# A change to a kernel

A Trainium2 kernel in raw Bass. Each change is traced through the code before it is run; then its result is given, and at the end why.

## The inputs

The reference program's inputs, by name, type and shape:

~~~text
L0_attn_a_x: float32 [4, 512, 128]
L0_attn_a_w_attn: float32 [128, 384]
L0_attn_a_w_proj: float32 [128, 128]
L0_attn_a_decay_raw: float32 [16]
L0_attn_b_xw: float32 [128]
L0_attn_b_rW: float32 [128, 128]
L0_attn_b_kW: float32 [128, 128]
L0_attn_b_vW: float32 [128, 128]
L0_attn_b_gW: float32 [128, 128]
L0_attn_b_r_la: float32 [64, 128]
L0_attn_b_r_lb: float32 [128, 64]
L0_attn_b_r_ll: float32 [128]
L0_attn_b_k_la: float32 [64, 128]
L0_attn_b_k_lb: float32 [128, 64]
L0_attn_b_k_ll: float32 [128]
L0_attn_b_v_la: float32 [64, 128]
L0_attn_b_v_lb: float32 [128, 64]
L0_attn_b_v_ll: float32 [128]
L0_attn_b_g_la: float32 [64, 128]
L0_attn_b_g_lb: float32 [128, 64]
L0_attn_b_g_ll: float32 [128]
L0_attn_b_d_la: float32 [64, 128]
L0_attn_b_d_lb: float32 [128, 64]
L0_attn_b_d_ll: float32 [128]
L0_attn_b_ln_w: float32 [8]
L0_attn_b_ln_b: float32 [8]
L0_attn_b_oW: float32 [128, 128]
L0_attn_b_init_state: float32 [16, 8, 8]
L0_attn_b_u: float32 [128]
L0_ffn_ln_g: float32 [128]
L0_ffn_ln_b: float32 [128]
L0_ffn_Wr: float32 [128, 7]
L0_ffn_W1: float32 [7, 128, 512]
L0_ffn_W3: float32 [7, 128, 512]
L0_ffn_W2: float32 [7, 512, 128]
L0_ffn_W1s: float32 [128, 512]
L0_ffn_W3s: float32 [128, 512]
L0_ffn_W2s: float32 [512, 128]
L1_attn_a_Wq: float32 [128, 1024]
L1_attn_a_Wkv: float32 [128, 128]
L1_attn_a_Wo: float32 [1024, 128]
L1_attn_b_w_qkv: float32 [128, 512]
L1_attn_b_b_qkv: float32 [512]
L1_attn_b_w_g: float32 [128, 256]
L1_attn_b_b_g: float32 [256]
L1_attn_b_w_p: float32 [256, 128]
L1_attn_b_b_p: float32 [128]
L1_ffn_gate_w: float32 [8, 128]
L1_ffn_w_gate: float32 [8, 128, 176]
L1_ffn_w_up: float32 [8, 128, 176]
L1_ffn_w_down: float32 [8, 176, 128]
L1_ffn_sw_gate: float32 [128, 176]
L1_ffn_sw_up: float32 [128, 176]
L1_ffn_sw_down: float32 [176, 128]
L1_ffn_shared_gate_w: float32 [1, 128]
~~~

## The kernel

This version passes the check below. Parts that the changes do not touch are left out, as marked.

~~~python
from contextlib import ExitStack
import concourse.bass as bass
from concourse import mybir
F32 = mybir.dt.float32
BF16 = mybir.dt.bfloat16
U32 = mybir.dt.uint32
ALU = mybir.AluOpType
ACT = mybir.ActivationFunctionType
AX = mybir.AxisListType
P = 128
B, T = 4, 512
TPB = T // P
NT = B * TPB
# ... lines 14 to 17 left out
W_HEADS, W_HD, LORA = 16, 8, 64
FF0_EXPERTS, FF0_DIM = 7, 512
ABSENT = 1e6
FF0_CAPACITY = -(-5 * (B * T // 2) * 2 // (4 * FF0_EXPERTS))
M_HEADS, M_HD = 16, 64
FF1_EXPERTS, FF1_DIM = 8, 176
OUT_PIECES = NT * P * 2 // 1024
R_HEADS, R_DK, R_DV = 8, 16, 32
MASKED = -1e30
POOL_TILES = 1
class Room:
    def __init__(self, nc, ctx):
        self.nc, self.ctx = nc, ctx
    def sb(self, name, shape, dt=F32):
        return self.ctx.enter_context(self.nc.sbuf_tensor(name, shape, dt, allow_name_mangling=True))
    def ps(self, name, shape, dt=F32):
        return self.ctx.enter_context(self.nc.psum_tensor(name, shape, dt, allow_name_mangling=True))
class Signal:
    def __init__(self, nc, ctx, name, lead=LEAD):
        self.sem = ctx.enter_context(nc.semaphore(name))
        self.lead = self.base = lead
    def at(self, n):
        return self.base + n
# ... lines 41 to 46 left out
    def link(self, ins):
        self.n += 1
        ins.then_inc(self.own_count.sem, 1)
        n = self.n if self.turn is None else self.turn * self.per + self.n
        self.engine.wait_ge(self.own_count.sem, self.own_count.base + n)
# ... lines 52 to 67 left out
def norm_transpose(nc, S, X, xnT, ident, twice=False, gain=None, shift=None, xn=None):
    rounds = 2 if twice else 1
    with ExitStack() as ctx:
        room = Room(nc, ctx)
# ... lines 72 to 74 left out
        ve, sd, rs = room.sb("ve", [P, B, TPB]), room.sb("sd", [P, B, TPB]), room.sb("rs", [P, B, TPB])
        tp = room.ps("tp", [P, B, T], F32)
# ... lines 77 to 87 left out
        def _(dve):
            own = Steps(dve, S["dve"])
            for r in range(rounds):
# ... lines 91 to 93 left out
                for step in range(B + 1):
                    b, done = step, step - 1
# ... lines 96 to 146 left out
def project_add(nc, S, X, Y, W, ident, KT, bias_row=None, ones_row=None):
    with ExitStack() as ctx:
        room = Room(nc, ctx)
        yT = room.sb("yT", [P, 2, KT * P], F32)
        tp = room.ps("tp", [P, 2, max(KT * P, 512)], F32)
        op = room.ps("op", [P, 2, 512], F32)
        turned, copied, ready, added = S["turned"], S["copied"], S["pready"], S["padded"]
# ... lines 154 to 197 left out
def route(nc, S, xnT, Wr, E, extra, capacity, gateT, C):
    EX = E + 1
    with ExitStack() as ctx:
        room = Room(nc, ctx)
# ... lines 202 to 211 left out
        lp = room.ps("lp", [P, 512], F32)
# ... lines 213 to 246 left out
        def _(dve):
            own = Steps(dve, S["dve"])
            link = own.link
            def bc(a, w=8):
                return a.unsqueeze(2).broadcast_to([P, a.shape[1], w])
# ... lines 252 to 298 left out
def experts(nc, S, X, xnT, gateT, sel, Wg, Wu, Wd, FT, ident, loaded, loaded_at):
    with ExitStack() as ctx:
        room = Room(nc, ctx)
        sg = room.sb("sg", [P, 2, T], F32)
        su = room.sb("su", [P, 2, T], F32)
        hid = room.sb("hid", [P, 2, T], F32)
# ... lines 305 to 308 left out
        po = room.ps("po", [P, T], F32)
        py = room.ps("py", [P, T], F32)
        proj, silu, hidden, down, copied, turned, added = (
# ... lines 312 to 349 left out
        def _(act):
            nc.scalar.preload_act_table(ACT.Silu)
            with act.Fori(0, B) as c:
                for f in range(FT):
                    act.wait_ge(proj.sem, proj.at(c * FT + f + 1))
                    nc.scalar.activation(sg[:, f % 2, :], pa[:, f % 2, :], ACT.Silu).then_inc(silu.sem, 1)
                act.wait_ge(down.sem, down.at(c * FT + FT))
                act.wait_ge(turned.sem, turned.at(c))
                nc.scalar.activation(oT[:, :], po[:, :], ACT.Copy).then_inc(copied.sem, 1)
        @block.vector
        def _(dve):
            own = Steps(dve, S["dve"])
            def add(c):
                dve.wait_ge(turned.sem, turned.at(c + 1))
                xs = X[:, bass.ds(c * TPB, TPB), :].rearrange("p n d -> p (n d)")
                nc.vector.tensor_tensor(xs, xs, py[:, :], ALU.add).then_inc(added.sem, 1)
# ... lines 366 to 384 left out
    for s in (copied, turned, added):
# ... lines 386 to 394 stand in the diff
    with ExitStack() as ctx:
        room = Room(nc, ctx)
        lg, l2, cand = room.sb("lg", [P, NT, 8]), room.sb("l2", [P, NT, 8]), room.sb("cand", [P, NT, 8])
        m1, v1, v2, ex = room.sb("m1", [P, NT]), room.sb("v1", [P, NT]), room.sb("v2", [P, NT]), room.sb("ex", [P, NT])
        ob = room.sb("ob", [P, PAIRS_, 8], BF16)
# ... lines 400 to 416 stand in the diff
            S[k] for k in ("have", "expd", "chosen", "counted", "m_spread", "m_inverted", "m_known", "m_targets"))
        turned, entered, proj, silu, opened, shared_hidden, hidden, down, taken = (
            S["m_" + k] for k in ("turned", "entered", "proj", "silu", "opened", "shared_hidden", "hidden", "down", "taken"))
        fetched = [S[f"m_fetched{e}"] for e in range(E)]
# ... lines 421 to 427 left out
        def _(sp):
# ... lines 429 to 435 left out
            for b in range(B):
                sp.dma_start(back[:, :, b * TPB:(b + 1) * TPB, :], rows[:, :, b * TPB:(b + 1) * TPB, :]).then_inc(returned[b].sem, 16)
        @block.gpsimd
        def _(pool):
            def multiply(j, f):
# ... lines 441 to 444 left out
                nc.gpsimd.tensor_tensor(hid[:, j % 2, f, :], sg[:, u % 2, :], su[:, u % 2, :], ALU.mult).then_inc(shared_hidden.sem, 1)
# ... lines 446 to 450 left out
            def put(j, e):
                pool.wait_ge(taken.sem, taken.at(j + 1))
# ... lines 453 to 474 left out
        def _(pe):
            def turn(e):
                pe.wait_ge(fetched[e].sem, fetched[e].at(48))
                if e:
                    pe.wait_ge(entered.sem, entered.at(e))
# ... lines 480 to 486 stand in the diff
                u = j * FT + f
                if 2 <= u < SHARED + 2:
                    pe.wait_ge(opened.sem, opened.at(u - 1))
                elif u >= 2:
# ... lines 491 to 496 left out
                nc.tensor.matmul(pu[:, u % 2, 0:width[kind]], Wu[:, at:at + P], x, start=True, stop=True).then_inc(proj.sem, 1)
            def down_products(j):
                kind, i = jobs[j]
                if kind == "shared":
                    pe.wait_ge(shared_hidden.sem, shared_hidden.at((j + 1) * FT))
                else:
# ... lines 503 to 513 stand in the diff
                pe.wait_ge(chosen.sem, chosen.at(1))
                flat = ob[:, :, :].rearrange("p n e -> p (n e)")
                nc.tensor.matmul(tp[:, 0:PAIRS_ * 8], C["upto"][:, :], flat, start=True, stop=True)
                nc.tensor.matmul(tp[:, PAIRS_ * 8:2 * PAIRS_ * 8], C["ones"][:, :], flat, start=True, stop=True).then_inc(counted.sem, 1)
            def invert(piece):
                pe.wait_ge(spread.sem, spread.at(piece + 1))
                for m in range(piece * PIECE, (piece + 1) * PIECE):
                    ins = nc.tensor.matmul(inverse, slot_of[:, m, :], told[:, m, :], start=(m == 0), stop=(m == PAIRS_ - 1))
                if piece == 3:
                    ins.then_inc(inverted.sem, 1)
# ... lines 524 to 527 left out
            for j, (kind, i) in enumerate(jobs):
                if kind == "expert" and i == 0:
                    down_products(j - 1)
# ... lines 531 to 546 stand in the diff
        @block.scalar
        def _(act):
            def enter(j):
                e = jobs[j][1]
                act.wait_ge(turned.sem, turned.at(e + 1))
                nc.scalar.activation(xsT[:, j % 2, :], tp[:, 0:CAP], ACT.Identity, bias=gb[:, 1:2], scale=gb[:, 0:1]).then_inc(entered.sem, 1)
            for j, (kind, i) in enumerate(jobs):
                if kind == "expert" and i == 0:
                    enter(j)
                for f in range(FT):
# ... lines 557 to 561 left out
                    nc.scalar.activation(sg[:, u % 2, 0:w], pa[:, u % 2, 0:w], ACT.Silu).then_inc(silu.sem, 1)
# ... lines 563 to 571 left out
        def _(dve):
            own = Steps(dve, S["dve"])
            link = own.link
            def bc(a, w):
                return a.unsqueeze(2).broadcast_to([a.shape[0], a.shape[1], w])
            def take(j):
                kind, i = jobs[j]
                dve.wait_ge(down.sem, down.at(j + 1))
                if kind == "shared":
                    xc = X[:, i * TPB:(i + 1) * TPB, :].rearrange("p n d -> p (n d)")
                    nc.vector.tensor_tensor(xc, xc, po[:, j % 2, :], ALU.add).then_inc(taken.sem, 1)
                    return
# ... lines 584 to 594 stand in the diff
            for k, (src, v) in enumerate(((lg, v1), (l2, v2))):
                link(nc.vector.tensor_reduce(v[:, :], src[:, :, :], AX.X, ALU.max))
                link(nc.vector.tensor_tensor(cand[:, :, :], src[:, :, :], bc(v[:, :], 8), ALU.is_equal))
# ... lines 598 to 616 left out
            link(nc.vector.scalar_tensor_tensor(pos[:, :, :], pos[:, :, :], float(CAP), first_row, ALU.min, ALU.add))
            link(nc.vector.tensor_tensor(pos[:, :, :], pos[:, :, :], o[:, :, :], ALU.mult))
            nc.vector.tensor_reduce(place[:, :], pos[:, :, :], AX.X, ALU.add)
            link(nc.vector.tensor_scalar(kept[:, :], kept[:, :], -1e6, 1e6, ALU.mult, ALU.add))
            link(nc.vector.tensor_tensor(place[:, :], place[:, :], kept[:, :], ALU.add))
# ... lines 622 to 628 stand in the diff
            link(nc.vector.reciprocal(gates[:, 0:NT], v1[:, :]))
            link(nc.vector.tensor_tensor(gates[:, NT:PAIRS_], ex[:, :], gates[:, 0:NT], ALU.mult))
# ... lines 631 to 637 stand in the diff
            told_ids = inverse[:, 0:TILES]
            nc.vector.tensor_scalar(second[:, :], told_ids, B * T + 0.5, -float(B * T), ALU.is_ge, ALU.mult)
            link(nc.vector.tensor_scalar(first[:, :], told_ids, -0.75, 0.25, ALU.add, ALU.max))
            link(nc.vector.tensor_tensor(second[:, :], second[:, :], first[:, :], ALU.add))
            nc.vector.tensor_copy(row_in[:, :], second[:, :]).then_inc(known.sem, 1)
# ... lines 643 to 645 left out
            nc.vector.tensor_copy(row_out[:, :], missing[:, :]).then_inc(targets.sem, 1)
            for j in range(1, B - 1):
                take(j)
            for j, (kind, i) in enumerate(jobs):
# ... lines 650 to 653 left out
                for f in range(FT):
# ... lines 655 to 658 left out
                    nc.vector.tensor_tensor(hid[:, j % 2, f, 0:CAP], sg[:, u % 2, 0:CAP], pu[:, u % 2, 0:CAP], ALU.mult).then_inc(hidden.sem, 1)
# ... lines 660 to 679 left out
def retention_project(nc, S, xnT, W, qT, kT, VG):
    with ExitStack() as ctx:
        room = Room(nc, ctx)
        t1, t2 = room.sb("t1", [P, T]), room.sb("t2", [P, T])
        qk = room.ps("qk", [P, 4, T])
        vg = room.ps("vg", [P, 4, 2, 256])
        qk_ready, rotated, vg_ready, vg_copied = (S[k] for k in ("qk_ready", "rotated", "vg_ready", "vg_copied"))
# ... lines 687 to 724 left out
def retention_heads(nc, S, X, W, qT, kT, VG, ident):
    GROUPS = R_HEADS // 4
    SETS = GROUPS * 2
    G = B * SETS
    PAIRS_ = TPB // 2
    with ExitStack() as ctx:
        room = Room(nc, ctx)
# ... lines 732 to 738 left out
        var, rs = room.sb("var", [P, 2, 2, R_HEADS]), room.sb("rs", [P, 2, 2, R_HEADS])
# ... lines 740 to 746 left out
        silued = S["silu"]
# ... lines 748 to 754 left out
        slots = range(G + SETS + 2)
# ... lines 756 to 938 left out
        def _(dve):
# ... lines 940 to 972 left out
            def gate(b, k):
                v = 2 * b + k
                dve.wait_ge(squared.sem, squared.at(v + 1))
                if k == 0:
                    dve.wait_ge(silued.sem, silued.at(b + 1))
                if v >= 2:
                    dve.wait_ge(scaled.sem, scaled.at(v - 1))
                n = b * TPB + 2 * k
                nc.vector.tensor_tensor(y0[:, k, :, :], tok[:, :].rearrange("p (t c) -> p t c", t=2), VG[:, n:n + 2, 1, :], ALU.mult).then_inc(gated.sem, 1)
# ... lines 982 to 986 left out
            def invert(b, k):
                dve.wait_ge(std_ready.sem, std_ready.at(2 * b + k + 1))
                nc.vector.reciprocal(rs[:, k, :, :], rs[:, k, :, :]).then_inc(rs_ready.sem, 1)
            def add(b, k):
                dve.wait_ge(ready.sem, ready.at(2 * b + k + 1))
                n = b * TPB + 2 * k
                x = X[:, n:n + 2, :].rearrange("p n d -> p (n d)")
                nc.vector.tensor_tensor(x, x, yo[:, 0:256], ALU.add).then_inc(added.sem, 1)
# ... lines 995 to 1029 left out
def retention(nc, S, X, C, D, ident):
    with ExitStack() as ctx:
        room = Room(nc, ctx)
        qT, kT = room.sb("qT", [P, B, T]), room.sb("kT", [P, B, T])
# ... lines 1034 to 1040 left out
        with nc.Block() as block:
            @block.sync
            def _(sp):
# ... lines 1044 to 1048 left out
                for i, key in enumerate(("re_bv", "re_bg")):
                    sp.dma_start(W["bvg"][:, i, :], D[key].broadcast_to([P, 256])).then_inc(big.sem, 16)
# ... lines 1051 to 1056 left out
            xnT = Room(nc, inner).sb("xnT", [P, B * T])
# ... lines 1058 to 1065 left out
def recurrent(nc, S, X, C, D, ident):
    DEC, V_, K, R, G_ = range(5)
    XW, U = 5, 6
    PAIRS_ = W_HD // 2
    SLOTS = B * PAIRS_
    with ExitStack() as ctx:
        room = Room(nc, ctx)
        xnT = room.sb("xnT", [P, B * T])
# ... lines 1074 to 1076 left out
        same, mean = room.sb("same", [P, P]), room.sb("mean", [P, P])
        init, eps, wo = room.sb("init", [P, W_HD, 1]), room.sb("eps", [P, 1]), room.sb("wo", [P, 2, P])
# ... lines 1079 to 1087 left out
                    sp.dma_start(d, src).then_inc(big.sem, 16)
        n_loads = len(loads)
# ... lines 1090 to 1096 stand in the diff
        bonus, bonus_v = room.sb("bonus", [P, T]), room.sb("bonus_v", [P, T])
        ys, sq, ln, rs, u = (room.sb(n, [P, T]) for n in ("ys", "sq", "ln", "rs", "u"))
        ph, pl, px, py = room.ps("ph", [P, 2, T]), room.ps("pl", [P, 2, T]), room.ps("px", [P, 3, T]), room.ps("py", [P, T])
        vd = D["v_rows"]
        (shifted, lerped, low, tanhed, high, mixed, projected, v_copied, k_copied, r_copied, silued, grown, decayed, placed, timed, scanned, weighted,
# ... lines 1102 to 1106 left out
        with nc.Block() as block:
            @block.sync
            def _(sp):
                for b in range(B):
# ... lines 1111 to 1115 left out
                    if b >= 2:
                        sp.wait_ge(timed.sem, timed.at(PAIRS_ * (b - 1)))
                    sp.wait_ge(v_stored.sem, v_stored.at(16 * (b + 1)))
                    for j in range(W_HD):
                        row = vd[b].rearrange("(h j) t -> h j t", j=W_HD)[:, j, :]
                        sp.dma_start(vb[:, b % 2, j, :], row.unsqueeze(1).broadcast_to([W_HEADS, W_HD, T])).then_inc(arrived[j // 2].sem, 16)
            @block.tensor
            def _(pe):
# ... lines 1124 to 1135 left out
                def back(b, i):
# ... lines 1137 to 1149 left out
                def project(b, n, bank):
                    pe.wait_ge(mixed.sem, mixed.at(5 * b + n + 1))
                    nc.tensor.matmul(px[:, bank, :], w[:, n - 1, :], xnT[:, b * T:(b + 1) * T], start=True, stop=False)
# ... lines 1153 to 1159 stand in the diff
                        pe.wait_ge(silued.sem, silued.at(b))
                    project(b, K, 1)
# ... lines 1162 to 1164 left out
                def project_g(b):
                    pe.wait_ge(k_copied.sem, k_copied.at(b + 1))
# ... lines 1167 to 1175 stand in the diff
                        if b:
                            pe.wait_ge(y_copied.sem, y_copied.at(b))
                            pe.wait_ge(squared.sem, squared.at(b))
                        pe.wait_ge(bonus_ready.sem, bonus_ready.at(b + 1))
                        nc.tensor.matmul(py[:, :], centre[:, :], bonus_v[:, :], start=True, stop=False).then_inc(bonus_used.sem, 1)
                    pe.wait_ge(weighted.sem, weighted.at(s + 1))
                    for i in range(2):
                        ins = nc.tensor.matmul(py[:, :], to_j[:, 2 * q + i, :], pr[:, s % 2, i, :], start=False, stop=(q == PAIRS_ - 1 and i == 1))
# ... lines 1184 to 1190 stand in the diff
                    pe.wait_ge(gated.sem, gated.at(b + 1))
# ... lines 1192 to 1198 stand in the diff
                low_rank(0, 1)
                back(0, 0)
                project_v(0)
                back(0, 1)
# ... lines 1203 to 1206 left out
                back(0, 2)
                project_r(0)
                project_g(0)
                spread_bonus(0)
# ... lines 1211 to 1217 stand in the diff
                        sum_rows(s - 1)
                    if q == 0 and n < B:
                        project_v(n)
                        back(n, 1)
                        low_decay(n)
                        low_rank(n, 2)
                    elif q == 1:
                        if n < B:
                            back_decay(n)
                            back(n, 2)
                            project_k(n)
                        if done >= 0:
                            variance(done)
# ... lines 1231 to 1246 stand in the diff
                    act.wait_ge(low.sem, low.at(4 * b + i + 1))
                    if i >= 2 or b:
# ... lines 1249 to 1251 left out
                def copy_v(b):
                    act.wait_ge(projected.sem, projected.at(4 * b + 1))
                    if b >= 2:
                        act.wait_ge(v_stored.sem, v_stored.at(16 * (b - 1)))
                        act.wait_ge(bonus_ready.sem, bonus_ready.at(b - 1))
                    nc.scalar.activation(v[:, b % 2, :], px[:, 0, :], ACT.Copy).then_inc(v_copied.sem, 1)
                def copy_k(b):
                    act.wait_ge(projected.sem, projected.at(4 * b + 2))
                    if b >= 2:
                        act.wait_ge(timed.sem, timed.at(PAIRS_ * (b - 1)))
                    nc.scalar.activation(k[:, b % 2, :], px[:, 1, :], ACT.Copy).then_inc(k_copied.sem, 1)
                def copy_r(b):
                    act.wait_ge(projected.sem, projected.at(4 * b + 3))
                    if b >= 2:
                        act.wait_ge(weighted.sem, weighted.at(PAIRS_ * (b - 1)))
                    nc.scalar.activation(r[:, b % 2, :], px[:, 0, :], ACT.Copy).then_inc(r_copied.sem, 1)
                def decays(b):
                    act.wait_ge(high.sem, high.at(4 * b + 3))
                    nc.scalar.activation(e1[:, :], pl[:, 1, :], ACT.Exp, bias=cols[:, DEC:DEC + 1]).then_inc(grown.sem, 1)
                    if b >= 2:
                        act.wait_ge(scanned.sem, scanned.at(PAIRS_ * (b - 1)))
                    act.wait_ge(grown.sem, grown.at(b + 1))
# ... lines 1274 to 1282 stand in the diff
                        act.wait_ge(gated.sem, gated.at(b))
                        act.wait_ge(var_ready.sem, var_ready.at(b))
                    nc.scalar.activation(sq[:, :], py[:, :], ACT.Square).then_inc(squared.sem, 1)
                    nc.scalar.activation(ys[:, :], py[:, :], ACT.Copy).then_inc(y_copied.sem, 1)
                def root(b):
                    act.wait_ge(var_ready.sem, var_ready.at(b + 1))
                    nc.scalar.activation(ln[:, :], px[:, 2, :], ACT.Ln, bias=eps[:, 0:1]).then_inc(logged.sem, 1)
                    act.wait_ge(logged.sem, logged.at(b + 1))
                    nc.scalar.activation(rs[:, :], ln[:, :], ACT.Exp, scale=-0.5).then_inc(rooted.sem, 1)
# ... lines 1292 to 1300 left out
                copy_r(0)
# ... lines 1302 to 1308 stand in the diff
                        if done >= 0:
                            save(done)
# ... lines 1311 to 1328 left out
            def _(pool):
# ... lines 1330 to 1333 left out
                for i in range(2):
                    nc.gpsimd.tensor_scalar(wo[:, i, :], w[:, 4, :], cols[:, 7 + i:8 + i], None, ALU.mult).then_inc(placed.sem, 1)
            @block.vector
            def _(dve):
# ... lines 1338 to 1350 left out
                def make_bonus(b):
                    dve.wait_ge(r_copied.sem, r_copied.at(b + 1))
                    dve.wait_ge(k_copied.sem, k_copied.at(b + 1))
                    if b:
                        dve.wait_ge(spread.sem, spread.at(b))
                    nc.vector.scalar_tensor_tensor(bonus[:, :], r[:, b % 2, :], cols[:, U:U + 1], k[:, b % 2, :], ALU.mult, ALU.mult).then_inc(bonused.sem, 1)
                def weigh_bonus(b):
                    dve.wait_ge(spread.sem, spread.at(b + 1))
# ... lines 1359 to 1365 stand in the diff
                    if q == 0:
                        dve.wait_ge(k_copied.sem, k_copied.at(b + 1))
                    if s >= PAIRS_:
                        dve.wait_ge(scanned.sem, scanned.at(s - PAIRS_ + 1))
                    nc.vector.tensor_tensor(kv[:, 2 * q:2 * q + 2, 1:T + 1], vb[:, b % 2, 2 * q:2 * q + 2, :],
                                            k[:, b % 2, :].unsqueeze(1).broadcast_to([P, 2, T]), ALU.mult).then_inc(timed.sem, 1)
# ... lines 1372 to 1380 left out
                def weigh(s):
# ... lines 1382 to 1385 left out
                    nc.vector.tensor_tensor(pr[:, s % 2, :, :], st[:, s % 2, :, 0:T], r[:, b % 2, :].unsqueeze(1).broadcast_to([P, 2, T]),
                                            ALU.mult).then_inc(weighted.sem, 1)
# ... lines 1388 to 1394 stand in the diff
                    nc.vector.tensor_tensor(u[:, :], ys[:, :], rs[:, :], ALU.mult).then_inc(gated.sem, 1)
                def add(b):
                    dve.wait_ge(ready.sem, ready.at(b + 1))
                    xb = X[:, b * TPB:(b + 1) * TPB, :].rearrange("p n d -> p (n d)")
                    nc.vector.tensor_tensor(xb, xb, px[:, 2, :], ALU.add).then_inc(added.sem, 1)
# ... lines 1400 to 1404 left out
                mix(0, 2)
# ... lines 1406 to 1426 stand in the diff
                        weigh(s)
                add(B - 1)
                own.close()
        for s, n in ((shifted, 2), (lerped, 2), (low, 4 * B), (tanhed, 4 * B), (high, 4 * B), (mixed, 5 * B), (projected, 4 * B), (v_copied, B), (k_copied, B),
                     (r_copied, B), (silued, B), (grown, B), (decayed, B), (placed, 3), (timed, SLOTS), (scanned, SLOTS), (weighted, SLOTS),
# ... lines 1432 to 1435 left out
def rotate(own, nc, dst, plain, partner, cos, sin, t1, t2):
    nc.vector.tensor_tensor(t1, plain, cos, ALU.mult)
    own.link(nc.vector.tensor_tensor(t2, partner, sin, ALU.mult))
    own.link(nc.vector.tensor_tensor(dst, t1, t2, ALU.add))
def mqa_keys(nc, S, xnT, wk, wv, tables, kT, V):
# ... lines 1441 to 1461 stand in the diff
            for h in range(2):
                nc.scalar.activation(V[:, h * 8:(h + 1) * 8, :], vp[:, h * 8:(h + 1) * 8, :], ACT.Copy)
        @block.vector
        def _(dve):
# ... lines 1466 to 1472 stand in the diff
    rotated.passed(B)
    vg_ready.passed(1)
def mqa_heads(nc, S, xnT, wq, tables, kT, V, YT, C, ident):
# ... lines 1476 to 1482 left out
    with ExitStack() as ctx:
        room = Room(nc, ctx)
        plain, shifted = room.sb("plain", [P, 2, T]), room.sb("shifted", [P, 2, T])
        qT = room.sb("qT", [P, 3, T])
        t1, t2 = room.sb("t1", [P, T]), room.sb("t2", [P, T])
        prob, probT = room.sb("prob", [P, 3, 2, T]), room.sb("probT", [P, 2, 2, T])
        nmax, rsum, inv = room.sb("nmax", [P, 3, 2, 2]), room.sb("rsum", [P, 3, 2, 2]), room.sb("inv", [P, 3, 2, 2])
        sc, tp = room.ps("sc", [P, 2, 2, T]), room.ps("tp", [P, 2, T])
        ob, qp = room.ps("ob", [P, T]), room.ps("qp", [P, T])
        projected, q_copied, rotated, scored, maxed, expd, scaled, turned, copied, valued, stored = (
# ... lines 1493 to 1495 left out
        def place(n):
# ... lines 1497 to 1644 left out
def project_turned(nc, S, X, YT, W, KT):
    with ExitStack() as ctx:
        room = Room(nc, ctx)
        op = room.ps("op", [P, B, T])
        ready = S["pready"]
# ... lines 1650 to 1666 left out
def attention_mqa(nc, S, X, C, D, ident):
    KT = M_HEADS * M_HD // P
    with ExitStack() as ctx:
        room = Room(nc, ctx)
        YT = room.sb("YT", [P, KT, B * T])
        wo = room.sb("wo", [P, KT, P])
        big = S["big"]
        with ExitStack() as inner:
            iroom = Room(nc, inner)
            xnT, kT, V = iroom.sb("xnT", [P, B * T]), iroom.sb("kT", [P, B, T]), iroom.sb("V", [P, NT, M_HD])
            wk, wv = iroom.sb("wk", [P, 2, P]), iroom.sb("wv", [P, M_HD])
            wq = iroom.sb("wq", [P, M_HEADS * M_HD])
            tables = {n: iroom.sb(n, [P, T]) for n in ("cos", "sin", "k_cos", "k_sin")}
# ... lines 1680 to 1720 left out
def decay_heads(nc, S, xnT, w, drow, softplus, V, qs, ks, parts_q, parts_k, log_dist, keep, weight, Y, C, ident):
    with ExitStack() as ctx:
        room = Room(nc, ctx)
# ... lines 1724 to 1735 left out
        (qk_ready, qk_copied, parts_cut, vg_ready, vg_copied, expd0, padded) = (
            S[k] for k in ("qk_ready", "qk_copied", "made", "vg_ready", "vg_copied", "expd", "wpad"))
# ... lines 1738 to 1743 left out
        logs, tables, kept = S["chosen"], S["counted"], S["parted"]
# ... lines 1745 to 1747 left out
        def at(p):
            return batch(p) % 2, p % A_PAIRS
# ... lines 1750 to 1786 left out
        def _(pe):
# ... lines 1788 to 1842 left out
            def crossed_scores(p, u):
# ... lines 1844 to 1848 left out
                def piece(e, kj, column, start, stop):
# ... lines 1850 to 1993 left out
        def _(dve):
# ... lines 1995 to 2018 left out
            def cut(g):
# ... lines 2020 to 2066 left out
def attention_decay(nc, S, X, C, D, ident):
    with ExitStack() as ctx:
        room = Room(nc, ctx)
        Y, wo = room.sb("Y", [P, NT, P]), room.sb("wo", [P, 1, P])
# ... lines 2071 to 2077 left out
            xnT, w = iroom.sb("xnT", [P, B * T]), iroom.sb("w", [P, 3 * P])
# ... lines 2079 to 2095 left out
def ffn0(nc, S, X, C, D, ident, turn, clear):
    E, F = FF0_EXPERTS, (FF0_EXPERTS + 1) * FF0_DIM
    with ExitStack() as ctx:
        room = Room(nc, ctx)
        Wg, Wu, Wd = room.sb("Wg", [P, F]), room.sb("Wu", [P, F]), room.sb("Wd", [P, F // P, P])
        Wr, gb = room.sb("Wr", [P, E]), room.sb("gb", [P, 2])
        xn, xnT = room.sb("xn", [P, NT, P]), room.sb("xnT", [P, B * T])
# ... lines 2103 to 2117 left out
def ffn1(nc, S, X, C, D, ident):
    E, F = FF1_EXPERTS, (FF1_EXPERTS + 1) * FF1_DIM
    FT = -(-F // P)
    with ExitStack() as ctx:
        room = Room(nc, ctx)
        Wg, Wu, Wd = room.sb("Wg", [P, FT * P]), room.sb("Wu", [P, FT * P]), room.sb("Wd", [P, FT, P])
        Wr, sel = room.sb("Wr", [P, E + 1]), room.sb("sel", [96, FT * P], BF16)
        xnT, gateT = room.sb("xnT", [P, B * T]), room.sb("gateT", [96, B * T], BF16)
        small, big, padded = S["small"], S["big"], S["wpad"]
        whole = F // P
        with nc.Block() as block:
            @block.sync
            def _(sp):
# ... lines 2131 to 2135 left out
                sp.dma_start(Wd[:, 0:whole, :], D["ff1_wd"][0:whole * P, :].rearrange("(f p) d -> p f d", p=P)).then_inc(big.sem, 16)
                sp.dma_start(Wd[0:F - whole * P, whole, :], D["ff1_wd"][whole * P:F, :]).then_inc(big.sem, 16)
                sp.wait_ge(small.sem, small.at(16))
            @block.gpsimd
            def _(pool):
                nc.gpsimd.memset(Wg[:, F:], 0.0)
                nc.gpsimd.memset(Wu[:, F:], 0.0)
                nc.gpsimd.memset(Wd[:, whole, :], 0.0).then_inc(padded.sem, 1)
# ... lines 2144 to 2147 left out
        experts(nc, S, X, xnT, gateT, sel, Wg, Wu, Wd, FT, ident, big.sem, big.at(80))
# ... lines 2149 to 2165 left out
def mixed_model(nc, D, out):
    with ExitStack() as ctx:
        room = Room(nc, ctx)
        X = room.sb("X", [P, NT, P])
        ident = room.sb("ident", [P, P])
# ... lines 2171 to 2177 stand in the diff
        D["rows_in"] = [nc.dram_tensor(f"rows_in{i}", (B * T, P), F32, kind="Internal").ap() for i in range(turns)]
        D["outbox"] = [nc.dram_tensor(f"outbox{i}", (2 * B * T, P), F32, kind="Internal").ap() for i in range(turns)]
        cleared = ctx.enter_context(nc.semaphore("cleared"))
        start = ctx.enter_context(nc.semaphore("start"))
        stored = ctx.enter_context(nc.semaphore("stored"))
# ... lines 2183 to 2192 left out
        with nc.Block() as block:
# ... lines 2194 to 2197 left out
            def _(sp):
# ... lines 2199 to 2202 left out
                sp.dma_start(ident[:, :], D["ident"]).then_inc(start, 16)
                for name in C:
                    sp.dma_start(C[name][:, :], D[name]).then_inc(start, 16)
                sp.wait_ge(start, 16 * (2 + len(C)))
# ... lines 2207 to 2221 left out
def constants():
# ... lines 2223 to 2226 left out
    p = np.arange(P)
    c = {"ident": np.eye(P, dtype=f32), "identb": bf(np.eye(P)),
         "upto": bf(p[:, None] <= p[None, :]), "ones": bf(np.ones((P, P))),
         "above": bf(np.where(p[None, :] > p[:, None], MASKED, 0.0)),
# ... lines 2231 to 2240 stand in the diff
        for part in range(3):
            for k in range(e):
# ... lines 2243 to 2280 left out
    same = (p[:, None] // W_HD == p[None, :] // W_HD).astype(f32)
# ... lines 2282 to 2286 left out
def kernel(**inputs):
# ... lines 2288 to 2294 left out
    data = {
        "x": a("L0_attn_a_x").reshape(B * T, P),
        "at_w": a("L0_attn_a_w_attn"), "at_wo": a("L0_attn_a_w_proj"), "at_decay": a("L0_attn_a_decay_raw").reshape(1, A_HEADS),
        "ff0_gb": cc(_np.stack([a("L0_ffn_ln_g"), a("L0_ffn_ln_b")], 1)), "ff0_wr": a("L0_ffn_Wr"),
        "ff0_wg": cc(_np.concatenate([a("L0_ffn_W1"), a("L0_ffn_W1s")[None]]).transpose(1, 0, 2).reshape(P, -1)),
        "ff0_wu": cc(_np.concatenate([a("L0_ffn_W3"), a("L0_ffn_W3s")[None]]).transpose(1, 0, 2).reshape(P, -1)),
# ... lines 2301 to 2310 left out
    wk, wv = a("L1_attn_a_Wkv")[:, :M_HD], a("L1_attn_a_Wkv")[:, M_HD:]
# ... lines 2312 to 2344 left out
~~~

## The check

Each version is built for the chip and then run in the instruction-level simulator with its race detector on. The run must end, and the outputs must be finite and agree with the reference within bounds. A version can fail by a data race, a semaphore race, a deadlock, NaN or inf, wrong values, a read of memory that it has not written, or a refusal by the build. The simulator fills memory that was never written with NaN and refuses most reads of bytes that still belong to an earlier tile.

## Change 1, to the kernel above

~~~diff
--- before.py
+++ after.py
@@ -386,9 +386,10 @@
         s.passed(B)
 def capacity_block(nc, S, X, xn, xnT, Wr, Wg, Wu, Wd, gb, rows_in, outbox, ident, C, loaded, loaded_at, clear_outbox, outbox_zeroed):
     E, FT, CAP = FF0_EXPERTS, FF0_DIM // P, FF0_CAPACITY
-    SLOTS, TILES, PAIRS_ = CAP // 3, 3 * FF0_EXPERTS, 2 * NT
+    TILES, PAIRS_ = 3 * FF0_EXPERTS, 2 * NT
+    FILLED = (P, P, CAP - 2 * P)
     PIECE = PAIRS_ // 4
-    assert SLOTS * 3 == CAP
+    assert 0 < FILLED[2] <= P
     jobs = [("shared", c) for c in range(B)] + [("expert", e) for e in range(E)]
     SHARED = B * FT
     width = {"shared": T, "expert": CAP}
@@ -400,17 +401,17 @@
         o, run_a, run_b, pos = (room.sb(n, [P, PAIRS_, 8]) for n in ("o", "run_a", "run_b", "pos"))
         kept, place, gates, off = (room.sb(n, [P, PAIRS_]) for n in ("kept", "place", "gates", "off"))
         steps, tile_of = room.sb("steps", [P, PAIRS_, TILES + 1]), room.sb("tile_of", [P, PAIRS_, TILES])
-        told, slot_of = room.sb("told", [P, PAIRS_, 2 * TILES]), room.sb("slot_of", [P, PAIRS_, SLOTS])
-        second, first, missing = (room.sb(n, [SLOTS, TILES]) for n in ("second", "first", "missing"))
-        slot_gate = room.sb("slot_gate", [SLOTS, TILES])
-        row_in, row_out = room.sb("row_in", [SLOTS, TILES], U32), room.sb("row_out", [SLOTS, TILES], U32)
+        told, slot_of = room.sb("told", [P, PAIRS_, 2 * TILES]), room.sb("slot_of", [P, PAIRS_, P])
+        second, first, missing = (room.sb(n, [P, TILES]) for n in ("second", "first", "missing"))
+        slot_gate = room.sb("slot_gate", [P, TILES])
+        row_in, row_out = room.sb("row_in", [P, TILES], U32), room.sb("row_out", [P, TILES], U32)
         sg, su, hid = room.sb("sg", [P, 2, T]), room.sb("su", [P, 2, T]), room.sb("hid", [P, 2, FT, T])
-        xs, xsT = room.sb("xs", [SLOTS, E, 3, P]), room.sb("xsT", [P, 2, CAP])
-        ys, back = room.sb("ys", [SLOTS, 2, 3, P]), room.sb("back", [P, 2, NT, P])
+        xs, xsT = room.sb("xs", [P, E, 3, P]), room.sb("xsT", [P, 2, CAP])
+        ys, back = room.sb("ys", [P, 2, 3, P]), room.sb("back", [P, 2, NT, P])
         pa, pu, po = (room.ps(n, [P, 2, T]) for n in ("pa", "pu", "po"))
         tp, lp = room.ps("tp", [P, T]), room.ps("lp", [P, T])
         logits = lp[:, 0:NT * 16].rearrange("p (n e) -> p n e", e=16)
-        inverse = lp[0:SLOTS, NT * 16:NT * 16 + 2 * TILES]
+        inverse = lp[:, NT * 16:NT * 16 + 2 * TILES]
         up_to = tp[:, 0:PAIRS_ * 8].rearrange("p (n e) -> p n e", e=8)
         total = tp[:, PAIRS_ * 8:2 * PAIRS_ * 8].rearrange("p (n e) -> p n e", e=8)
         have, expd, chosen, counted, spread, inverted, known, targets = (
@@ -480,7 +481,7 @@
                 else:
                     pe.wait_ge(chosen.sem, chosen.at(2))
                 for c in range(3):
-                    ins = nc.tensor.transpose(tp[:, c * SLOTS:(c + 1) * SLOTS], xs[:, e, c, :], ident[0:SLOTS, 0:SLOTS])
+                    ins = nc.tensor.transpose(tp[:, c * P:(c + 1) * P], xs[:, e, c, :], ident[:, :])
                 ins.then_inc(turned.sem, 1)
             def up(j, f):
                 kind, i = jobs[j]
@@ -503,11 +504,11 @@
                     pe.wait_ge(hidden.sem, hidden.at((j + 1) * FT - SHARED))
                 if j >= 2:
                     pe.wait_ge(taken.sem, taken.at(j - 1))
-                tiles, m = (TPB, P) if kind == "shared" else (3, SLOTS)
+                filled = (P,) * TPB if kind == "shared" else FILLED
                 at = (E if kind == "shared" else i) * FT
-                for c in range(tiles):
+                for c, m in enumerate(filled):
                     for f in range(FT):
-                        ins = nc.tensor.matmul(po[0:m, j % 2, c * P:(c + 1) * P], hid[:, j % 2, f, c * m:(c + 1) * m], Wd[:, at + f, :],
+                        ins = nc.tensor.matmul(po[0:m, j % 2, c * P:(c + 1) * P], hid[:, j % 2, f, c * P:c * P + m], Wd[:, at + f, :],
                                                start=(f == 0), stop=(f == FT - 1))
                 ins.then_inc(down.sem, 1)
             def count():
@@ -531,16 +532,13 @@
                     turn(0)
                 for f in range(FT):
                     up(j, f)
-                    if j == 0 and f == 2:
+                    if j == 0 and f == 1:
                         count()
                     if f == 1 and j >= 1 and not (kind == "expert" and i == 0):
                         down_products(j - 1)
-                    if j == 2 and f == 2:
-                        invert(0)
-                        invert(1)
-                    if j == 2 and f == 3:
-                        invert(2)
-                        invert(3)
+                    if j == 3 and f == 0:
+                        for piece in range(4):
+                            invert(piece)
                     if f == 2 and kind == "expert" and i + 1 < E:
                         turn(i + 1)
             down_products(len(jobs) - 1)
@@ -584,11 +582,15 @@
                 before = sum(1 for q in range(j) if jobs[q][0] == "expert" and q % 2 == j % 2)
                 if before:
                     dve.wait_ge(stored[j % 2].sem, stored[j % 2].at(PUT * before))
-                nc.vector.tensor_tensor(ys[:, j % 2, :, :], po[0:SLOTS, j % 2, 0:3 * P].rearrange("p (c d) -> p c d", d=P),
-                                        bc(slot_gate[:, 3 * i:3 * i + 3], P), ALU.mult).then_inc(taken.sem, 1)
+                nc.vector.tensor_tensor(ys[:, j % 2, 0:2, :], po[:, j % 2, 0:2 * P].rearrange("p (c d) -> p c d", d=P),
+                                        bc(slot_gate[:, 3 * i:3 * i + 2], P), ALU.mult)
+                last = slice(0, FILLED[2])
+                nc.vector.tensor_scalar(ys[last, j % 2, 2, :], po[last, j % 2, 2 * P:3 * P], slot_gate[last, 3 * i + 2:3 * i + 3], None,
+                                        ALU.mult).then_inc(taken.sem, 1)
             rank = C["rank"][:, 0:8].unsqueeze(1).broadcast_to([P, NT, 8])
             first_row = C["first_row"][:, 0:8].unsqueeze(1).broadcast_to([P, PAIRS_, 8])
             edges = C["edges"][:, :].unsqueeze(1).broadcast_to([P, PAIRS_, TILES + 1])
+            nc.vector.memset(ys[:, :, 2, :], 0.0)
             link(nc.vector.memset(lg[:, :, :], -3e38))
             dve.wait_ge(have.sem, have.at(1))
             link(nc.vector.tensor_copy(lg[:, :, 0:E], logits[:, :, 0:E]))
@@ -622,7 +624,7 @@
             link(nc.vector.tensor_tensor(steps[:, :, :], bc(place[:, :], TILES + 1), edges, ALU.is_ge))
             link(nc.vector.tensor_reduce(off[:, :], steps[:, :, 1:TILES + 1], AX.X, ALU.add))
             nc.vector.tensor_tensor(tile_of[:, :, :], steps[:, :, 0:TILES], steps[:, :, 1:TILES + 1], ALU.subtract)
-            link(nc.vector.scalar_tensor_tensor(off[:, :], off[:, :], -float(SLOTS), place[:, :], ALU.mult, ALU.add))
+            link(nc.vector.scalar_tensor_tensor(off[:, :], off[:, :], -float(P), place[:, :], ALU.mult, ALU.add))
             nc.vector.tensor_tensor(told[:, :, 0:TILES], tile_of[:, :, :], bc(C["ids"][:, :], TILES), ALU.mult)
             dve.wait_ge(expd.sem, expd.at(2))
             link(nc.vector.tensor_scalar(v1[:, :], ex[:, :], 1.0, None, ALU.add))
@@ -631,7 +633,7 @@
             link(nc.vector.tensor_tensor(told[:, :, TILES:2 * TILES], tile_of[:, :, :], bc(gates[:, :], TILES), ALU.mult))
             for piece in range(4):
                 m = slice(piece * PIECE, (piece + 1) * PIECE)
-                nc.vector.tensor_tensor(slot_of[:, m, :], bc(off[:, m], SLOTS), C["slots"][:, :].unsqueeze(1).broadcast_to([P, PIECE, SLOTS]),
+                nc.vector.tensor_tensor(slot_of[:, m, :], bc(off[:, m], P), C["slots"][:, :].unsqueeze(1).broadcast_to([P, PIECE, P]),
                                         ALU.is_equal).then_inc(spread.sem, 1)
             take(0)
             dve.wait_ge(inverted.sem, inverted.at(1))
@@ -1090,7 +1092,8 @@
         norm_transpose(nc, S, X, xnT, ident)
         dx, lerp = room.sb("dx", [P, B, T]), room.sb("lerp", [P, B, T])
         th, part = room.sb("th", [P, 2, T]), room.sb("part", [P, 5, T])
-        v, k, r, g = (room.sb(n, [P, 2, T]) for n in ("v", "k", "r", "g"))
+        v, k, r = (room.sb(n, [P, 2, T]) for n in ("v", "k", "r"))
+        g = room.sb("g", [P, 3, T])
         e1, dec = room.sb("e1", [P, T]), room.sb("dec", [P, 2, 2, T + 1])
         vb, kv = room.sb("vb", [P, 2, W_HD, T]), room.sb("kv", [P, W_HD, T + 1])
         st, pr = room.sb("st", [P, 2, 2, T + 1]), room.sb("pr", [P, 2, 2, T])
@@ -1153,7 +1156,7 @@
                     nc.tensor.matmul(px[:, bank, :], w[:, n - 1, :], part[:, n, :], start=False, stop=True).then_inc(projected.sem, 1)
                 def project_v(b):
                     if b:
-                        pe.wait_ge(r_copied.sem, r_copied.at(b))
+                        pe.wait_ge(bonus_ready.sem, bonus_ready.at(b))
                     project(b, V_, 0)
                 def project_k(b):
                     if b:
@@ -1167,9 +1170,7 @@
                     project(b, G_, 1)
                 def spread_bonus(b):
                     pe.wait_ge(bonused.sem, bonused.at(b + 1))
-                    if b >= 2:
-                        pe.wait_ge(added.sem, added.at(b - 1))
-                    nc.tensor.matmul(px[:, 2, :], same[:, :], bonus[:, :], start=True, stop=True).then_inc(spread.sem, 1)
+                    nc.tensor.matmul(px[:, 0, :], same[:, :], bonus[:, :], start=True, stop=True).then_inc(spread.sem, 1)
                 def sum_rows(s):
                     b, q = divmod(s, PAIRS_)
                     if q == 0:
@@ -1184,7 +1185,8 @@
                     ins.then_inc(summed.sem, 1)
                 def variance(b):
                     pe.wait_ge(squared.sem, squared.at(b + 1))
-                    pe.wait_ge(bonus_ready.sem, bonus_ready.at(min(b + 2, B)))
+                    if b:
+                        pe.wait_ge(added.sem, added.at(b))
                     nc.tensor.matmul(px[:, 2, :], mean[:, :], sq[:, :], start=True, stop=True).then_inc(var_ready.sem, 1)
                 def output(b):
                     pe.wait_ge(logged.sem, logged.at(b + 1))
@@ -1192,7 +1194,7 @@
                     for t in range(TPB):
                         cut = slice(t * P, (t + 1) * P)
                         nc.tensor.matmul(px[:, 2, cut], u[:, cut], wo[:, 0, :], start=True, stop=False)
-                        ins = nc.tensor.matmul(px[:, 2, cut], g[:, b % 2, cut], wo[:, 1, :], start=False, stop=True)
+                        ins = nc.tensor.matmul(px[:, 2, cut], g[:, b % 3, cut], wo[:, 1, :], start=False, stop=True)
                     ins.then_inc(ready.sem, 1)
                 pe.wait_ge(big.sem, big.at(16 * n_loads))
                 low_rank(0, 0)
@@ -1211,7 +1213,7 @@
                 low_rank(1, 0)
                 low_rank(1, 1)
                 back(1, 0)
-                for s in range(SLOTS + 3):
+                for s in range(SLOTS + 4):
                     b, q = divmod(s, PAIRS_)
                     n, done = b + 1, b - 1
                     if 0 < s <= SLOTS:
@@ -1231,16 +1233,17 @@
                     elif q == 2:
                         if n < B:
                             project_r(n)
-                        if done >= 0:
-                            output(done)
                         if n < B:
                             project_g(n)
-                    elif q == 3 and n < B:
-                        spread_bonus(n)
+                    elif q == 3:
+                        if n < B:
+                            spread_bonus(n)
                         if n + 1 < B:
                             low_rank(n + 1, 0)
                             low_rank(n + 1, 1)
                             back(n + 1, 0)
+                        if done >= 0:
+                            output(done)
             @block.scalar
             def _(act):
                 def tanh(b, i):
@@ -1274,9 +1277,9 @@
                     nc.scalar.activation(dec[:, b % 2, :, 1:T + 1], e1[:, :].unsqueeze(1).broadcast_to([P, 2, T]), ACT.Exp, scale=-1.0).then_inc(decayed.sem, 1)
                 def silu(b):
                     act.wait_ge(projected.sem, projected.at(4 * b + 4))
-                    if b >= 2:
-                        act.wait_ge(ready.sem, ready.at(b - 1))
-                    nc.scalar.activation(g[:, b % 2, :], px[:, 1, :], ACT.Silu).then_inc(silued.sem, 1)
+                    if b >= 3:
+                        act.wait_ge(ready.sem, ready.at(b - 2))
+                    nc.scalar.activation(g[:, b % 3, :], px[:, 1, :], ACT.Silu).then_inc(silued.sem, 1)
                 def save(b):
                     act.wait_ge(summed.sem, summed.at(PAIRS_ * (b + 1)))
                     if b:
@@ -1302,7 +1305,7 @@
                 silu(0)
                 tanh(1, 0)
                 tanh(1, 1)
-                for s in range(SLOTS + 3):
+                for s in range(SLOTS + 4):
                     b, q = divmod(s, PAIRS_)
                     n, done = b + 1, b - 1
                     if q == 0:
@@ -1359,7 +1362,7 @@
                     dve.wait_ge(v_copied.sem, v_copied.at(b + 1))
                     if b:
                         dve.wait_ge(bonus_used.sem, bonus_used.at(b))
-                    nc.vector.tensor_tensor(bonus_v[:, :], px[:, 2, :], v[:, b % 2, :], ALU.mult).then_inc(bonus_ready.sem, 1)
+                    nc.vector.tensor_tensor(bonus_v[:, :], px[:, 0, :], v[:, b % 2, :], ALU.mult).then_inc(bonus_ready.sem, 1)
                 def outer(s):
                     b, q = divmod(s, PAIRS_)
                     dve.wait_ge(arrived[q].sem, arrived[q].at(32 * (b + 1)))
@@ -1388,7 +1391,7 @@
                 own = Steps(dve, S["dve"])
                 def gate(b):
                     dve.wait_ge(rooted.sem, rooted.at(b + 1))
-                    own.link(nc.vector.tensor_tensor(rs[:, :], rs[:, :], g[:, b % 2, :], ALU.mult))
+                    own.link(nc.vector.tensor_tensor(rs[:, :], rs[:, :], g[:, b % 3, :], ALU.mult))
                     dve.wait_ge(y_copied.sem, y_copied.at(b + 1))
                     if b:
                         dve.wait_ge(ready.sem, ready.at(b))
@@ -1406,21 +1409,21 @@
                 make_bonus(0)
                 dve.wait_ge(placed.sem, placed.at(3))
                 outer(0)
-                for s in range(SLOTS + 3):
+                for s in range(SLOTS + 4):
                     b, q = divmod(s, PAIRS_)
                     n, done = b + 1, b - 1
-                    if q == 2 and done >= 0:
-                        gate(done)
+                    if q == 0 and b < B:
+                        weigh_bonus(b)
                     if q < 3 and n < B:
                         mix(n, q)
                     if q == 3 and n < B:
                         make_bonus(n)
                     if q == 3 and done >= 0:
-                        add(done)
+                        gate(done)
                     if s < SLOTS:
                         scan(s)
-                    if q == 0 and b < B:
-                        weigh_bonus(b)
+                    if q == 0 and done >= 1:
+                        add(done - 1)
                     if s + 1 < SLOTS:
                         outer(s + 1)
                     if s < SLOTS:
@@ -1441,21 +1444,22 @@
     with ExitStack() as ctx:
         room = Room(nc, ctx)
         t1, t2 = room.sb("t1", [P, T]), room.sb("t2", [P, T])
-        kp = room.ps("kp", [P, 2, T])
+        kp = room.ps("kp", [P, 2, 2, T])
         vp = room.ps("vp", [P, NT, M_HD])
         qk_ready, rotated, vg_ready = S["qk_ready"], S["rotated"], S["vg_ready"]
         block = ctx.enter_context(nc.Block())
         @block.tensor
         def _(pe):
-            for n in range(NT):
-                ins = nc.tensor.matmul(vp[:, n, :], xnT[:, n * P:(n + 1) * P], wv[:, :], start=True, stop=True)
-            ins.then_inc(vg_ready.sem, 1)
             for b in range(B):
-                if b >= 1:
-                    pe.wait_ge(rotated.sem, rotated.at(b))
+                if b >= 2:
+                    pe.wait_ge(rotated.sem, rotated.at(b - 1))
                 for i in range(2):
-                    ins = nc.tensor.matmul(kp[:, i, :], wk[:, i, :], xnT[:, b * T:(b + 1) * T], start=True, stop=True)
+                    ins = nc.tensor.matmul(kp[:, b % 2, i, :], wk[:, i, :], xnT[:, b * T:(b + 1) * T], start=True, stop=True)
                 ins.then_inc(qk_ready.sem, 1)
+                if b == 1:
+                    for n in range(NT):
+                        ins = nc.tensor.matmul(vp[:, n, :], xnT[:, n * P:(n + 1) * P], wv[:, :], start=True, stop=True)
+                    ins.then_inc(vg_ready.sem, 1)
         @block.scalar
         def _(act):
             act.wait_ge(vg_ready.sem, vg_ready.at(1))
@@ -1466,7 +1470,7 @@
             own = Steps(dve, S["dve"])
             for b in range(B):
                 dve.wait_ge(qk_ready.sem, qk_ready.at(b + 1))
-                rotate(own, nc, kT[:, b, :], kp[:, 0, :], kp[:, 1, :], tables["k_cos"][:, :], tables["k_sin"][:, :], t1[:, :], t2[:, :])
+                rotate(own, nc, kT[:, b, :], kp[:, b % 2, 0, :], kp[:, b % 2, 1, :], tables["k_cos"][:, :], tables["k_sin"][:, :], t1[:, :], t2[:, :])
                 dve.sem_inc(rotated.sem, 1)
             own.close()
     qk_ready.passed(B)
@@ -2171,7 +2175,7 @@
         C = {name: room.sb(name, shape, dt) for name, shape, dt in (
             ("identb", [P, P], BF16), ("upto", [P, P], BF16), ("ones", [P, P], BF16), ("above", [P, P], BF16), ("above2", [P, 2 * P], BF16), ("below", [P, P], BF16),
             ("rank", [P, 8], F32), ("first_row", [P, 8], F32), ("ids", [P, 2 * NT], F32),
-            ("edges", [P, 3 * FF0_EXPERTS + 1], F32), ("slots", [P, FF0_CAPACITY // 3], F32))}
+            ("edges", [P, 3 * FF0_EXPERTS + 1], F32), ("slots", [P, P], F32))}
         D = dict(D)
         D["v_rows"] = [nc.dram_tensor(f"v_rows{b}", (P, T), F32, kind="Internal").ap() for b in range(B)]
         turns = sum(1 for layer in LAYERS if layer in (2, 4))
@@ -2231,10 +2235,10 @@
          "above2": bf(np.tile(np.where(p[None, :] > p[:, None], MASKED, 0.0), (1, 2))),
          "keep": (p[None, :] >= p[:, None]).astype(f32),
          "below": bf(np.where(p[None, :] < p[:, None], MASKED, 0.0)),
-         "first_row": np.broadcast_to(np.arange(8) * float(FF0_CAPACITY) - 1.0, (P, 8)).astype(f32),
+         "first_row": np.broadcast_to(np.arange(8) * 3.0 * P - 1.0, (P, 8)).astype(f32),
          "ids": (np.arange(2)[None, :, None] * B * T + p[:, None, None] * NT + np.arange(NT)[None, None, :] + 1.0).reshape(P, 2 * NT).astype(f32),
-         "edges": np.broadcast_to(np.arange(3 * FF0_EXPERTS + 1) * float(FF0_CAPACITY // 3), (P, 3 * FF0_EXPERTS + 1)).astype(f32),
-         "slots": np.broadcast_to(np.arange(FF0_CAPACITY // 3), (P, FF0_CAPACITY // 3)).astype(f32),
+         "edges": np.broadcast_to(np.arange(3 * FF0_EXPERTS + 1) * float(P), (P, 3 * FF0_EXPERTS + 1)).astype(f32),
+         "slots": np.broadcast_to(np.arange(P), (P, P)).astype(f32),
          "rank": np.broadcast_to(8.0 - np.arange(8), (P, 8)).astype(f32)}
     for name, e, d in (("ff1_sel", FF1_EXPERTS + 1, FF1_DIM),):
         sel = np.zeros((96, -(-e * d // P) * P), f32)
~~~

### Trace

1. Hunks, in order.
 - capacity_block header: SLOTS is dropped; FILLED = (P, P, CAP - 2P) is added.
 - Rooms: slot_of's last dim becomes P; second, first, missing, slot_gate, row_in, row_out, xs and ys get 128 partitions; `inverse` covers all of lp's partitions.
 - turn: 128x128 transposes into tp.
 - down_products: m per tile.
 - Schedule: count at f == 1; the four inverts at j == 3, f == 0.
 - take: split in two; a memset of ys tile 2 is added.
 - off and slot_of are scaled by P.
 - recurrent: g gets 3 slots; the bonus product moves from px bank 2 to bank 0; variance waits on `added`; output moves to q == 3; loops run to SLOTS + 4; the DVE order changes.
 - mqa_keys: kp is double-buffered; the vp products move after b == 1.
 - constants: slots [P, P], first_row, edges.

2. Capacity arithmetic. 10240/28 rounds up to CAP = 366, so FILLED = (128, 128, 110) and the assert holds. TILES = 21. Edges are k*128 for k = 0..21, ending at 2688 = 7*384. first_row is 384e - 1. A position 1..366 gives place 384e + 0..365, so tile 3e + 0..2 with last offset 109. `off` subtracts 128 times the edges passed. A dropped pair, shifted by 1e6, passes 21 edges and its offset matches no slot. Consistent.

3. Are rows 110..127 of tile 2 ever unwritten where read? No pair maps there, so `inverse` is 0 and first = max(-0.75, 0.25) = 0.25, with second 0: the gather index is row 0. slot_of has 128 stationary columns, so the matmul writes all 128 partitions of lp columns 256..297. xs is filled by gathers in lines left out; none of those names SLOTS, or the diff would have had to touch it. turn then reads 128 full rows and writes tp columns 0..383 of 512; enter reads 0..365, which is tile order c*128 + p. Correct.

4. down_products, expert: tile 2 uses hid columns 256..365, all inside the written 0:CAP, and writes po[0:110, j%2, 256:384]. take reads tiles 0 and 1 over 128 partitions and tile 2 over `last` = 0:110. No unwritten po row is read. Both instructions have one PSUM tensor input, and the scalar pointer [110, 1] is in SBUF at partition 0. ys rows 110..127 of tile 2 come from the new memset.

5. Is the memset ordered before the put? It is unlinked, but many `link` calls on the same engine follow, each waiting for a later instruction; ScalarE and VectorE queues are strict FIFO by the Trainium skill's PSUM page. The same skill's vector page warns that a same-engine read-after-write needs a wait or an intervening instruction; here dozens of waited instructions lie between. The first half of take and the tensor_scalar write disjoint tiles; `taken` rises on the second, which comes after the first on that FIFO, and put waits taken.at(j + 1). No hole.

6. count at j == 0, f == 1 waits chosen.at(1). That comes from DVE after `have`, which depends on the router products ahead of the job loop in left-out lines. tp is next written by turn(0), behind chosen.at(2). The visible part closes.

7. inverts at j == 3, f == 0. DVE: spread 1..4, take(0), wait inverted, then take(1), take(2). take(0) needs down.at(1), issued at j == 1, f == 1. down_products(2) at j == 3, f == 1 waits taken.at(1), which is take(0). down_products(3) waits taken.at(2), take(1), after the inverts. No cycle there. up(3, 0), u = 12, waits opened.at(11), where the old last invert stood after up(2, 3), which waits opened.at(10). If Pool's gathers, waiting on `known`, sat before multiply(2, 0), this could lock; Pool's job order is left out, and nothing printed shows that.

8. lp bank: the start flag at m == 0 clears bits over the bank, not data, and the logits are read long before `spread`. Harmless.

9. Recurrent, px bank 0: writers are project_v(b), project_r(b), spread_bonus(b), project_v(b + 1). spread_bonus(b) waits bonused(b + 1), set by make_bonus, which waits r_copied(b + 1): the copy has left the bank. project_v(b + 1) waits bonus_ready.at(b + 1), set by weigh_bonus(b), the reader. So PE and DVE never meet there unordered.

10. px bank 2: variance(b) waits added.at(b), so add(b - 1) has read output(b - 1). Ln is read before output through `logged`. At b = 0 nobody used the bank in this block, since the bonus moved away. The dropped bonus_ready wait guarded only that old tenant.

11. Deadlock trial at the q == 0 boundary, b = 2. PE step 7: spread_bonus(2) needs make_bonus(2), first on DVE in step 7; then output(0) needs gate(0), next on DVE. gate(0) needs rooted(1), from variance(0) at PE step 5. DVE step 8: weigh_bonus(2) needs spread(3) from PE step 7; add(0) needs ready.at(1), also PE step 7. PE step 8: project_v(3) needs bonus_ready.at(3), DVE step 8. PE step 9: variance(1) needs added.at(1), DVE step 8, and squared.at(2), save(1) at ACT step 8, which needs gated.at(1) from DVE step 7. All edges point backward.

12. First trip: weigh_bonus(0) at step 0 needs spread(1), PE's prologue, fed by make_bonus(0) before the loop. Last trips: step 16 does add(2), step 17 variance(3), step 19 gate(3) and output(3), then add(B - 1). `added` and `ready` both total 4. At s = 19, n = 5, and the printed guards exclude new work. ACT's range also grows; part of its body is left out, but guards on n that held at s = 15 hold there too.

13. Does g with three slots survive? silu(3) overwrites slot 0 and waits ready.at(1), output(0), which itself waited gate(0). silu(2) writes fresh slot 2. gate and output index b % 3. gate(b) rewrites u after ready.at(b). rs: root(b) follows var_ready, squared, and save(b), which waited gated.at(b). No overlap.

14. Space: slot_of grows 768 B, g 2048 B, slots 24 B; small. The other room changes add partitions only. PSUM: kp 4 banks plus vp 2 is 6 of 8.

15. mqa_keys: b = 2 waits rotated.at(1) and b = 3 rotated.at(2), freeing kp slots 0 and 1. DVE reads b % 2 after qk_ready. vp is written once, after b = 1, then vg_ready; ACT waits for it.

16. Weighing: every printed access closes. The riskiest new access is the bonus product in px bank 0, closed by `pe.wait_ge(bonus_ready.sem, bonus_ready.at(b))`. The remaining doubt is Pool's unprinted order against the later inverts. The forecast is a pass.

Verdict before the run: it passes the check (chance of passing: 82 in 100).

### Result

The version passed the check. It also gave the right result on a Trainium2 chip.

## Why change 1 passed

A near version read memory that it had not written, or went out of bounds:

~~~text
RuntimeError: Attempt to read data for sbuf tensor ys_4196 (id: 93) accessed memory that's potentially conflicting with
  - pt_436 (line 32, 
~~~

From that version to this one:

~~~diff
--- before.py
+++ after.py
@@ -591,4 +591,5 @@
             first_row = C["first_row"][:, 0:8].unsqueeze(1).broadcast_to([P, PAIRS_, 8])
             edges = C["edges"][:, :].unsqueeze(1).broadcast_to([P, PAIRS_, TILES + 1])
+            nc.vector.memset(ys[:, :, 2, :], 0.0)
             link(nc.vector.memset(lg[:, :, :], -3e38))
             dve.wait_ge(have.sem, have.at(1))
~~~

The easiest place to break is `ys` tile 2. CAP is 366, so `FILLED` is (128, 128, 110). For an expert, `take` writes tiles 0 and 1 on all 128 partitions, but tile 2 only on `last`, partitions 0 to 109, because `down_products` fills just `po[0:110, ...]` there. Rows 110 to 127 of `ys[:, :, 2, :]` have no other printed writer. `nc.vector.memset(ys[:, :, 2, :], 0.0)` gives both `ys` buffers defined bytes before any expert result is taken. Before this change, `ys` had 122 partitions and `take` wrote all of them in all three tiles, so it needed no memset.

The near version lacks only that line. Its message reports a read of `ys_4196` that conflicts with `pt_436`: by the checker's rule, bytes not yet rewritten still belong to an earlier tensor. The reader is likely the store in `put`, whose body is left out; the message as printed does not name the instruction. The memset has no link of its own, but linked instructions on the same in-order engine follow it, and `put` waits on `taken`, which rises on the later `tensor_scalar`. Its partitions 0 to 109 are then overwritten on each expert. What the near version would give on a chip is not run.

The trace in hindsight. The forecast was right. Steps 4 and 5 decided it: step 4 limits the third tile to 110 partitions and gives rows 110 to 127 of `ys` to the memset, and step 5 orders that memset before the store. Step 16 ranked the bonus product in px bank 0 as the riskiest access, while the near version broke in `ys`. Step 3 inferred the gathers that fill `xs`, step 6 relied on the unprinted router part, step 7 left the Pool order open, and step 12 relied on guards in an unprinted scalar body. The pass shows no failure from these in the simulated run; the chip result was also right, but proves no ordering on every schedule.

To carry over. When a tile is widened to 128 partitions but its last piece is still computed on fewer, check who writes the remaining rows before a full-height read or store, and that this write is ordered before it.
